# A change to a kernel

A Trainium2 kernel in raw Bass. Each change is traced through the code before it is run; then its result is given, and at the end why.

## The inputs

From the reference program:

~~~python
kernel_name = 'mk_decoder_preln_d1_seqx_r4_1e4f9d'
~~~

The reference program's inputs, by name, type and shape:

~~~text
x: float32 [2, 512, 1024]
ctx_4096: float32 [2, 1024, 1024]
L0_attn_q_codes: int32 [1024, 4096]
L0_attn_q_scales: float32 [8, 4096]
L0_attn_k_codes: int32 [1024, 1024]
L0_attn_k_scales: float32 [8, 1024]
L0_attn_v_codes: int32 [1024, 1024]
L0_attn_v_scales: float32 [8, 1024]
L0_attn_o_codes: int32 [4096, 1024]
L0_attn_o_scales: float32 [32, 1024]
L0_xattn_x1_scale: float32 [1]
L0_xattn_x1_zp: float32 [1]
L0_xattn_x2_scale: float32 [1]
L0_xattn_x2_zp: float32 [1]
L0_ffn_weight: float32 [1024, 1024]
~~~

## The kernel

This version passes the check below. Parts that the changes do not touch are left out, as marked.

~~~python
from contextlib import ExitStack
import numpy as np
import concourse.bass as bass
from concourse import mybir
ALU = mybir.AluOpType
ACT = mybir.ActivationFunctionType
AX_X = mybir.AxisListType.X
F32 = mybir.dt.float32
F16 = mybir.dt.float16
BF16 = mybir.dt.bfloat16
I32 = mybir.dt.int32
P = 128
B, S, D = 2, 512, 1024
NH, NKV, HD, GS = 32, 8, 128, 128
RF = NH // NKV
TT = B * S // P
TB = S // P
KB = D // P
CTX = 1024
NB = D // S
EPS = 1e-5
LN_AT_ONCE = 4
CODE_ZERO = 8.0
SOFT_SCALE = float(HD) ** -0.5
MASKED = -1e30
QMAX = 255.0
Q_MID = 128.0
ROUND = 1.5 * 2.0 ** 23
H_UP = 2.0 ** 10
W_UP = 2.0 ** 12
P_UP = 2.0 ** 15
O_UP = 2.0 ** 6
F_UP = 2.0 ** 14
PIECE = 512
CHUNK = 8 * PIECE
KV_CHUNKS = 4
KV_TILES = 8 * KV_CHUNKS
ROPE_KV = KV_TILES // 2
FIRST_PIECES = 8 * (KV_CHUNKS + 1)
N_PIECES = 8 * (KV_CHUNKS + 2 * NKV)
SLOTS = B * RF
N_SLOTS = NKV * SLOTS
O_LAG = TB + 1
SLOT_PIECES = {
# ... lines 45 to 51 left out
NEXT_FROM = 3
Q_AHEAD = 2
def slot_pieces(i, first, last):
    out, at = [], 0
    for s in range(SLOTS):
        for what in SLOT_PIECES.get(s, []):
            if what[0] == "Q" and s >= NEXT_FROM and last:
                continue
            if s == i and not (what[0] == "Q" and s < NEXT_FROM and first):
                out.append((at, what))
            at += 1
    return out
def piece_at(what, last=False):
    return next(at for s in range(SLOTS) for at, w in slot_pieces(s, False, last) if w == what)
CTX_GROUPS = B * KB // 4
PER_BODY = 16
BODY_BASE = FIRST_PIECES - 2
START = ([("roots", 0), ("norm", 0), ("norm", 1), ("constants", 0), ("norm", 2), ("norm", 3)]
# ... lines 70 to 74 left out
SCORE_UNITS = [[(3, 0)], [(2, 0), (0, 384)], [(1, 0)]]
SCORE_AT = {3: 0, 2: 512, 0: 896, 1: 1024}
SCORE_COL = {3: 0, 2: 1, 0: 2, 1: 3}
PROB_UNITS = [[(0, 0)], [(1, 0), (3, 384)], [(2, 0)]]
PROB_AT = {0: 0, 1: 512, 3: 896, 2: 1024}
PROB_W = 1280
UNIT_AT = [0, 512, 1024]
UNIT_W = [512, 512, 256]
BY_ACT = (0, 2, 3, 4)
BY_DVE = (1, 5, 6, 7)
def build(nc, x_in, ctx_in, codes, scales, q_scales, q_scalars, ffn_w, rope_cos, rope_sin, ident_in, mask_in, out):
    with ExitStack() as ctx:
        def sb(name, shape, dt):
            return ctx.enter_context(nc.sbuf_tensor(name, shape, dt))
        def psum(name):
            return ctx.enter_context(nc.psum_tensor(name, [P, 2, 512], F32))
        def sem(name):
            return ctx.enter_context(nc.semaphore(name))
# ... lines 93 to 101 left out
        q_sb = sb("q_sb", [P, 2, S], F16)
        rot = sb("rot", [P, S], F32)
# ... lines 104 to 116 left out
        row_sum = sb("row_sum", [P, 4], F32)
        row_inv = sb("row_inv", [P, 4], F32)
        scal = sb("scal", [P, 10], F32)
        ones_b = sb("ones_b", [P, P], BF16)
        ctx_raw = sb("ctx_raw", [P, S], F32)
        sums = sb("sums", [P, 8], F32)
        def words(t, pattern, rows):
            return t.rearrange(pattern).bitcast(F32).rearrange("p (r n) -> p r n", r=rows)
# ... lines 125 to 132 left out
        q_acc, q_part = wa32[:, 2, 0:S], [wa32[:, 2, S:2 * S], wa32[:, 3, 0:S]]
# ... lines 134 to 143 left out
        def bw_T(k0, k1, l):
            place, first = bw_place[k0 // 3]
            return place[:, k0 - first:k1 - first, l, :]
        BW_RUNS = [[(0, 3), (3, 4)], [(4, 6), (6, 8)]]
        def i2_tile(m):
            return i2_place[(m // 2) % 2][:, m // 4, m % 2, :]
        proj_ps, score_ps, probT_ps, out_ps = psum("proj_ps"), psum("score_ps"), psum("probT_ps"), psum("out_ps")
# ... lines 151 to 161 left out
        norm_ready = sem("norm_ready")
        h_turned = sem("h_turned")
        h_hi = sem("h_hi")
        h_ready = sem("h_ready")
        q_scale_landed = sem("q_scale_landed")
        q_scale_ready = sem("q_scale_ready")
        q_done = sem("q_done")
        q_taken = sem("q_taken")
        q_summed = sem("q_summed")
        q_added = sem("q_added")
        proj_done = sem("proj_done")
        proj_swapped = sem("proj_swapped")
        proj_read = sem("proj_read")
        sin_done = sem("sin_done")
        rope_summed = sem("rope_summed")
        rope_hi = sem("rope_hi")
        proj_ready = sem("proj_ready")
        s_done = sem("s_done")
        max_raw = sem("max_raw")
        max_ready = sem("max_ready")
        exp_done = sem("exp_done")
        inv_ready = sem("inv_ready")
        norm_done = sem("norm_done")
        t_done = sem("t_done")
# ... lines 186 to 196 left out
        ctx_shifted = sem("ctx_shifted")
        ctx_ready = sem("ctx_ready")
# ... lines 199 to 228 left out
        def piece_region(what):
            kind, a, b = what
            return (w_a, (2 * a + b) * PIECE) if kind == "Q" else (w_b, (TB * a + b) * PIECE)
        def body_base(g):
            return g * PER_BODY + BODY_BASE
        def cut_index(g, what):
            return g * (TB * NB) + (8 * KV_CHUNKS + TB * what[1] + what[2])
        def q_free(g, i, what):
            return (g if i >= NEXT_FROM else g - 1) * (SLOTS * KB) + (RF + what[1] + 1) * KB
        def first_and_last(g):
            return isinstance(g, int) and g == 0, isinstance(g, int) and g == NKV - 1
        def each_group(eng, body):
            body(0)
            with eng.Fori(1, CTX_GROUPS + 1) as g:
                body(g, True)
            with eng.Fori(CTX_GROUPS + 1, NKV - 1) as g:
                body(g)
            body(NKV - 1)
        def ctx_half(g, i):
            q = (g - 1) * SLOTS + i
            dst = i2_place[i // 4][:, bass.ds(g - 1, 1), (i // 2) % 2, (i % 2) * S:(i % 2 + 1) * S]
            return q, dst.rearrange("p a n -> p (a n)")
        block = ctx.enter_context(nc.Block())
        @block.sync
        def _(sp):
            def load_piece(n, r):
                sp.dma_start(stage_c[:, r, :], codes[bass.ds(n, 1), :, :].rearrange("a p n -> (a p) n"))\
                    .then_inc(stage_landed[r], 16)
                sp.dma_start(stage_s[:, r, :],
                             scales[bass.ds(n, 1), :].broadcast_to([P, PIECE])).then_inc(stage_landed[r], 16)
# ... lines 259 to 264 left out
            with sp.Fori(1, N_PIECES // 2) as m:
                for r in range(2):
                    sp.wait_ge(piece_done, m * 2 + (r - 1))
                    load_piece(m * 2 + r, r)
            sp.wait_ge(q_done, KB * N_SLOTS)
            for t in range(KB):
                if t >= 3:
# ... lines 272 to 278 left out
        def _(pe):
            def three_products(o, stat, mov, first, last):
                pe.matmul(o, stat(0), mov(0), start=first, stop=False)
                pe.matmul(o, stat(0), mov(1), start=False, stop=False)
                return pe.matmul(o, stat(1), mov(0), start=False, stop=last)
# ... lines 284 to 298 left out
            def turn_h(t):
                pe.wait_ge(norm_ready, t + 1)
                if t >= 3:
                    pe.wait_ge(h_ready, 2 * t - 4)
                for u in range(2):
                    for k in range(4):
                        mm = pe.transpose(h_banks[t % 3][:, u, k * P:(k + 1) * P],
                                          hn[:, t % 4, (4 * u + k) * P:(4 * u + k + 1) * P], ident[:, :])
                    mm.then_inc(h_turned, 1)
            def kv_tile(n):
                c, j = divmod(n, 8)
                w = (w_a, w_b)[c % 2]
                if c < 2:
                    head, tok = j % RF, (j // RF) * S
                    proj_tile(n, n % 2, (w, head * KB * P), True, tok, (piece_done, 8 * c + 2 * head + 2))
                else:
                    proj_tile(n, n % 2, (w, 0), False, j * P, (piece_done, 8 * c + 8))
# ... lines 316 to 328 left out
            def q_block(p, i, g, kb):
# ... lines 330 to 337 left out
                if kb < 2:
                    if isinstance(p, int) and p == 0:
                        pe.wait_ge(proj_swapped, KV_TILES - 1 + kb)
                        pe.wait_ge(proj_read, KV_TILES - 1 + kb)
# ... lines 342 to 346 left out
                    pe.wait_ge(q_summed, p * 4 + (BY_DVE.index(kb - 2) + 1))
                col = h * KB * P + kb * P
                for l in range(2):
                    mm = pe.matmul(proj_ps[:, kb % 2, :], w_a[:, 0, col:col + P], hT[:, l, kb, b * S:(b + 1) * S],
                                   start=l == 0, stop=l == 1)
                mm.then_inc(q_done, 1)
            def scores(p, i, g, u):
                b, r = i // RF, (3 * i + u) % 2
                if u == 0:
                    pe.wait_ge(proj_ready, p + (ROPE_KV + 1))
                if not (isinstance(p, int) and 3 * p + u < 2):
                    pe.wait_ge(exp_done, p * 3 + (u - 1))
                for qb, off in SCORE_UNITS[u]:
                    w = (qb + 1) * P
                    o = score_ps[:, r, off:off + w]
                    q = [q_sb[:, l, qb * P:(qb + 1) * P] for l in range(2)]
                    k = [k_sb[:, bass.ds(g, 1), l, b * S:b * S + w].rearrange("p a t -> p (a t)") for l in range(2)]
                    pe.matmul(o, q[0], k[0], start=True, stop=False)
                    pe.matmul(score_ps[:, r, off + w - P:off + w], ident_b[:, :], mask_b[:, :],
                              start=False, stop=False)
                    pe.matmul(o, q[0], k[1], start=False, stop=False)
                    mm = pe.matmul(o, q[1], k[0], start=False, stop=True)
                mm.then_inc(s_done, 1)
            def turn(p, i, u):
                r = (3 * i + u) % 2
                if u == 0:
                    pe.wait_ge(norm_done, p + 1)
                if not (isinstance(p, int) and 3 * p + u < 2):
                    pe.wait_ge(probT_ready, p * 3 + (u - 1))
                for kb, off in PROB_UNITS[u]:
                    for qb in range(kb, TB):
                        mm = pe.transpose(probT_ps[:, r, off + (qb - kb) * P:off + (qb - kb + 1) * P],
                                          prob[:, SCORE_AT[qb] + kb * P:SCORE_AT[qb] + (kb + 1) * P], ident[:, :])
                mm.then_inc(t_done, 1)
            def weigh(p, i, g, r):
                b = i // RF
                pe.wait_ge(probT_ready, p * 3 + 3)
                order = [(0, 0, 0), (0, 0, 1)] + [(kb, l, m) for kb in range(1, TB) for l, m in ((0, 0), (0, 1), (1, 0))]
                for kb, l, m in order + [(0, 1, 0)]:
                    w = (TB - kb) * P
                    mm = pe.matmul(out_ps[:, r, kb * P:S],
                                   v_sb[:, bass.ds(g, 1), l, b * TB + kb, :].rearrange("p a d -> p (a d)"),
                                   probT[:, m, PROB_AT[kb]:PROB_AT[kb] + w],
                                   start=(kb, l, m) == (0, 0, 0), stop=(kb, l, m) == (0, 1, 0))
                mm.then_inc(pv_done, 1)
            def o_tile(g, i, k, r, heads):
                t = (2 * (i - O_LAG) + k) % 16
                b, nh, tb = t // 8, (t // 4) % 2, t % 4
                back = (i - O_LAG) // RF
                if k == 0 and 0 in heads:
                    pe.wait_ge(ao_ready, g * SLOTS + RF * (back + 1))
                    if b == 0:
                        lastg = isinstance(g, int) and (g if i >= O_LAG else g - 1) == NKV - 1
                        gb = g if i >= O_LAG else g - 1
                        pe.wait_ge(piece_done, body_base(gb) + (piece_at(("O", nh, RF - 1), lastg) + 1))
                for h in heads:
                    mm = three_products(out_ps[:, r, :], lambda l: ao[:, b, h, l, tb * P:(tb + 1) * P],
                                        lambda l: w_b[:, l, (nh * RF + h) * PIECE:(nh * RF + h + 1) * PIECE],
                                        h == 0, h == RF - 1)
                if RF - 1 in heads:
                    mm.then_inc(o_done, 1)
            def out_bank(i, use):
                return (3 * i + use) % 2
            def wait_out_bank(p, use):
                small = isinstance(p, int)
                if use == 0 and not (small and p < 2):
                    pe.wait_ge(ao_ready, min(p - 1, N_SLOTS) if small else p - 1)
                if use == 1 and not (small and p <= O_LAG):
                    pe.wait_ge(o_added, p * 2 + (-2 * O_LAG))
                if use == 2:
                    pe.wait_ge(o_added, p * 2 + (1 - 2 * O_LAG))
            def slot(g, i, after_o=lambda k: None):
                p = g * SLOTS + i
                known = isinstance(p, int)
                prev = (g, i - 1) if i else (g - 1, SLOTS - 1)
                ahead = (g, i + Q_AHEAD) if i < SLOTS - Q_AHEAD else (g + 1, i + Q_AHEAD - SLOTS)
                has_prev = not (known and (p == 0 or p > N_SLOTS))
                has_scores = not (known and p >= N_SLOTS)
                has_ahead = not (known and p >= N_SLOTS - Q_AHEAD)
                has_o = not (known and p < O_LAG)
                def next_blocks(*kbs):
                    if has_ahead:
                        for kb in kbs:
                            q_block(p + Q_AHEAD, ahead[1], ahead[0], kb)
                if has_prev:
                    turn(p - 1, prev[1], 0)
                    turn(p - 1, prev[1], 1)
                if has_scores:
                    scores(p, i, g, 0)
                    scores(p, i, g, 1)
                if has_prev:
                    turn(p - 1, prev[1], 2)
                if known and p == N_SLOTS - 1:
                    column_sums()
                next_blocks(0, 1)
                if has_o:
                    wait_out_bank(p, 0)
                    o_tile(g, i, 0, out_bank(i, 0), (0, 1))
                next_blocks(2, 3)
                if has_scores:
                    scores(p, i, g, 2)
                if has_o:
                    o_tile(g, i, 0, out_bank(i, 0), (2, 3))
                    after_o(0)
                next_blocks(4, 5)
                if has_prev:
                    wait_out_bank(p, 1)
                    weigh(p - 1, prev[1], prev[0], out_bank(i, 1))
                next_blocks(6, 7)
                if has_o:
                    wait_out_bank(p, 2)
                    o_tile(g, i, 1, out_bank(i, 2), range(RF))
                    after_o(1)
            def column_sums():
                pe.wait_ge(scal_ready, 1)
                pe.wait_ge(ctx_ready, 2 * B * KB)
                pe.wait_ge(q_summed, 4 * N_SLOTS)
                for b in range(B):
                    for h in range(NB):
                        if b:
                            pe.wait_ge(cc_ready, h + 1)
                        for k in range(KB):
                            mm = pe.matmul(proj_ps[:, h, :], ones_b[:, :], i2_tile(b * KB + k)[:, h * S:(h + 1) * S],
                                           start=(k == 0), stop=(k == KB - 1))
                        mm.then_inc(col_summed, 1)
            def turn_weights(t):
                pe.wait_ge(wf_ready, t + 1)
                banks = (score_ps, proj_ps)[t % 2]
                if t == 1:
                    pe.wait_ge(cc_ready, B * NB)
                if t >= 2:
                    pe.wait_ge(wf_split, 2 * t - 2)
                for u in range(2):
                    for k in range(4):
                        mm = pe.transpose(banks[:, u, k * P:(k + 1) * P],
                                          wf_out[:, t % 2, (4 * u + k) * P:(4 * u + k + 1) * P], ident[:, :])
                    mm.then_inc(wf_turned, 1)
            def turn_i1(t):
                pe.wait_ge(i1_ready, t + 1)
                if t >= 1:
                    pe.wait_ge(i1T_ready, t)
                i1_ps = probT_ps[:, 0, :].bitcast(BF16)
                for k in range(KB):
                    mm = pe.transpose(i1_ps[:, k * P:(k + 1) * P], i1[:, t % 2, k * P:(k + 1) * P], ident_b[:, :])
                mm.then_inc(i1_turned, 1)
# ... lines 492 to 504 left out
            def turn_h3(t):
                pe.wait_ge(h3_ready, t + 1)
                for u in range(2):
                    if t == 0:
                        pe.wait_ge(o_added, 2 * N_SLOTS)
                    else:
                        pe.wait_ge(h3_split, 2 * t - 1 + u)
                    for k in range(4):
                        mm = pe.transpose(out_ps[:, u, k * P:(k + 1) * P],
                                          h3[t % 2][:, (4 * u + k) * P:(4 * u + k + 1) * P], ident[:, :])
                    mm.then_inc(h3_turned, 1)
            def dense(t):
                pe.wait_ge(h3_split, 2 * t + 2)
                for h in range(NB):
                    if t >= 1:
                        pe.wait_ge(y_ready, 2 * t - 1 + h)
                    for k in range(KB):
                        mm = three_products(proj_ps[:, h, :], lambda l: h3_T[:, t % 2, l, k, :],
                                            lambda l: bw_T(k, k + 1, l)[:, 0, h * S:(h + 1) * S], k == 0, k == KB - 1)
                    mm.then_inc(ffn_done, 1)
            for p in range(Q_AHEAD):
                for kb in range(KB):
                    q_block(p, p, 0, kb)
            def body(g, with_ctx=False):
                for i in range(SLOTS):
                    slot(g, i)
# ... lines 531 to 544 left out
        def _(act):
            act.dma_start(ident[:, :], ident_in).then_inc(const_landed, 16)
            act.dma_start(swapped[:, 0:P], mask_in).then_inc(const_landed, 16)
            act.dma_start(cos_t[:, :], rope_cos).then_inc(const_landed, 16)
            act.dma_start(sin_t[:, :], rope_sin).then_inc(const_landed, 16)
            act.dma_start(scal[:, 0:4], q_scalars.broadcast_to([P, 4])).then_inc(scal_landed, 16)
            n_root = [0]
            def next_roots(k):
                n_root[0] += 1
                act.wait_ge(var_ready, n_root[0])
                act.activation(root[:, 1, 0:k], root[:, 0, 0:k], ACT.Sqrt).then_inc(root_ready, 1)
            def piece(n, r, region, free=None):
                w, col = region
                act.wait_ge(piece_scaled, n + 1)
                if free is not None:
                    act.wait_ge(*free)
                act.activation(w[:, 0, col:col + PIECE], stage_s[:, r, :], ACT.Copy, scale=W_UP)\
                    .then_inc(piece_hi, 1)
            def swap(src, rope_n):
                if rope_n is not None:
                    act.wait_ge(rope_summed, rope_n)
                act.activation(swapped[0:64, :], src[64:128, :], ACT.Copy)
                act.activation(swapped[64:128, :], src[0:64, :], ACT.Copy).then_inc(proj_swapped, 1)
            def rope_part(n_rope, dst, free=None):
                act.wait_ge(rope_summed, n_rope + 1)
                if free is not None:
                    act.wait_ge(*free)
                act.activation(dst, rot[:, :], ACT.Copy).then_inc(rope_hi, 1)
            def h_part(t):
                for u in range(2):
                    act.wait_ge(h_turned, 2 * t + u + 1)
                    act.activation(hT[:, 0, 4 * u:4 * u + 4, t * P:(t + 1) * P],
                                   h_banks[t % 3][:, u, :].rearrange("p (k t) -> p k t", k=4), ACT.Copy, scale=H_UP)\
                        .then_inc(h_hi, 1)
            def kv_piece(m):
                c, j = divmod(m, 8)
                piece(m, m % 2, ((w_a, w_b)[c % 2], j * PIECE), (proj_done, 8 * (c - 1)) if c >= 2 else None)
# ... lines 582 to 618 left out
            def q_swap(p):
                act.wait_ge(q_summed, p * 4 + 4)
                swap(q_acc, p + 16)
            def q_hi(p, first):
                rope_part(p + 16, q_sb[:, 0, :], None if first else (s_done, p * 3))
            def probT_part(p, i, u):
                r = (3 * i + u) % 2
                act.wait_ge(t_done, p * 3 + (u + 1))
                if u == 0 and not (isinstance(p, int) and p == 0):
                    act.wait_ge(pv_done, p)
                act.activation(probT[:, 0, UNIT_AT[u]:UNIT_AT[u] + UNIT_W[u]], probT_ps[:, r, 0:UNIT_W[u]],
                               ACT.Copy, scale=P_UP).then_inc(probT_hi, 1)
            def exps(p, i, u):
                r = (3 * i + u) % 2
                act.wait_ge(max_ready, p * 2 + (1 if u < 2 else 2))
                if u == 0 and not (isinstance(p, int) and p == 0):
                    act.wait_ge(t_done, p * 3)
                for qb, off in SCORE_UNITS[u]:
                    w, c = (qb + 1) * P, SCORE_COL[qb]
                    ins = act.activation(prob[:, SCORE_AT[qb]:SCORE_AT[qb] + w], score_ps[:, r, off:off + w], ACT.Exp,
                                         bias=neg_max[:, c:c + 1], scale=SOFT_SCALE,
                                         accum_out=row_sum[:, c:c + 1])
                ins.then_inc(exp_done, 1)
            def cut_piece(g, at, what):
                if isinstance(g, int) and g == 0:
                    free = (proj_done, KV_TILES)
                elif what[1] == 0:
                    free = (o_done, g * 16 + (-4))
                else:
                    free = (o_done, g * 16)
                piece(cut_index(g, what), at % 2, piece_region(what), free)
            def slot(g, i, with_ctx=False):
# ... lines 651 to 657 left out
                has_ahead = not (known and p >= N_SLOTS - Q_AHEAD)
                def q_takes(*kbs):
                    if has_ahead:
                        for kb in kbs:
                            q_take(p + Q_AHEAD, (i + Q_AHEAD) % SLOTS, kb)
                if has_prev:
                    probT_part(p - 1, pi, 0)
                    probT_part(p - 1, pi, 1)
                if has_next:
                    q_swap(p + 1)
                if with_ctx:
                    q, _ = ctx_half(g, i)
                    tile = ctx_rows[bass.ds((g - 1) * 4 + i // 2, 1), :, (i % 2) * S:(i % 2 + 1) * S]
                    act.dma_start(ctx_raw[:, :], tile.rearrange("a p n -> (a p) n")).then_inc(ctx_landed, 16)
                if has_prev:
                    probT_part(p - 1, pi, 2)
                q_takes(0)
                if has_scores:
                    exps(p, i, 0)
                q_takes(2)
                if has_scores:
                    exps(p, i, 1)
                q_takes(3)
                if has_next:
                    q_hi(p + 1, False)
                if has_scores:
                    exps(p, i, 2)
                    for at, what in slot_pieces(i, first, last):
                        if what[0] == "O":
                            cut_piece(g, at, what)
                q_takes(4)
                if with_ctx:
                    act.wait_ge(ctx_landed, q * 16 + 16)
                    act.activation(ctx_raw[:, :], ctx_raw[:, :], ACT.Identity, scale=scal[:, 5:6],
                                   bias=scal[:, 3:4]).then_inc(ctx_scaled, 1)
                if not has_next and has_scores:
                    weight_sums(0)
                    weight_sums(1)
                if has_prev:
                    pb = pi // RF
                    act.wait_ge(pv_done, p)
                    if not (known and p - 1 < SLOTS):
                        act.wait_ge(o_done, g * 16 + (8 * pb - 8) if i else g * 16 - 12)
                    act.activation(ao[:, pb, pi % RF, 0, :], out_ps[:, (3 * i + 1) % 2, :], ACT.Copy,
                                   scale=O_UP / P_UP).then_inc(ao_hi, 1)
            for kb in BY_ACT:
# ... lines 704 to 706 left out
            for kb in BY_ACT:
                q_take(1, 1, kb)
            def body(g, with_ctx=False):
                for i in range(SLOTS):
                    slot(g, i, with_ctx)
            def weight_sums(t):
                act.wait_ge(wf_landed[t % 3], 16 * (t // 3 + 1))
                if t >= 2:
                    act.wait_ge(wf_diff, t - 1)
                act.activation(wf_sign[t % 2], wf_raw[t % 3], ACT.Abs, accum_out=sums[:, t % 2:t % 2 + 1])\
                    .then_inc(own_act, 1)
                act.wait_ge(own_act, t + 1)
                act.activation(wf_sign[t % 2], wf_raw[t % 3], ACT.Sign).then_inc(wf_abs, 1)
            def weight_hi(t):
                for u in range(2):
                    act.wait_ge(wf_turned, 2 * t + u + 1)
                    for k0, k1 in BW_RUNS[u]:
                        a, b = (k0 - 4 * u) * P, (k1 - 4 * u) * P
                        ins = act.activation(bw_T(k0, k1, 0)[:, :, t * P:(t + 1) * P],
                                             (score_ps, proj_ps)[t % 2][:, u, a:b].rearrange("p (k t) -> p k t", t=P),
                                             ACT.Copy, scale=F_UP)
                    ins.then_inc(wf_hi, 1)
            def x1_scale(t):
                act.wait_ge(x1_normed, t + 1)
                act.activation(xn[t % 2], xn[t % 2], ACT.Identity, scale=scal[:, 4:5],
                               bias=scal[:, 1:2]).then_inc(x1_scaled, 1)
            def x1_sum(t):
                act.wait_ge(x1_shifted, t + 1)
                if t >= 2:
                    act.wait_ge(i1_turned, t - 1)
                act.activation(i1[:, t % 2, :], xn[t % 2], ACT.Identity, scale=1.0,
                               accum_out=sums[:, 4 + t % 2:5 + t % 2]).then_inc(i1_ready, 1)
            def i1_T_part(t):
                act.wait_ge(i1_turned, t + 1)
                act.activation(i1_T[:, t % 2, :, :].rearrange("p k t -> p (k t)"),
                               probT_ps[:, 0, :].bitcast(BF16), ACT.Copy).then_inc(i1T_ready, 1)
            def h3_part(t):
                for u in range(2):
                    act.wait_ge(h3_turned, 2 * t + u + 1)
                    act.activation(h3_T[:, t % 2, 0, 4 * u:4 * u + 4, :],
                                   out_ps[:, u, :].rearrange("p (k t) -> p k t", k=4), ACT.Copy, scale=H_UP)\
                        .then_inc(h3_hi, 1)
# ... lines 749 to 773 left out
        def _(pool):
            def sine(n_rope, n):
                pool.wait_ge(proj_swapped, n + 1)
                pool.tensor_tensor(swapped[:, :], swapped[:, :], sin_t[:, :], ALU.mult).then_inc(sin_done, 1)
            def norm(qb):
                at, w, col = SCORE_AT[qb], (qb + 1) * P, SCORE_COL[qb]
                return pool.tensor_tensor(prob[:, at:at + w], prob[:, at:at + w],
                                          row_inv[:, col:col + 1].broadcast_to([P, w]), ALU.mult)
            pool.wait_ge(const_landed, 16 * 4)
            for n in range(16):
                sine(n, n)
            def q_add(p, j):
                pool.wait_ge(q_taken, p * 4 + (j + 2))
                if j == 1:
                    pool.wait_ge(q_added, p * 3 + 1)
                else:
                    pool.wait_ge(q_summed, p * 4 + (1 if j == 0 else 2))
                pool.tensor_tensor(q_acc, q_acc, q_part[j % 2], ALU.add).then_inc(q_added, 1)
            for j in range(3):
                q_add(0, j)
            sine(16, KV_TILES)
            for j in range(3):
                q_add(1, j)
            def body(g, with_ctx=False):
                for i in range(SLOTS):
                    p = g * SLOTS + i
                    has_ahead = not (isinstance(p, int) and p >= N_SLOTS - Q_AHEAD)
                    if not (isinstance(p, int) and p >= N_SLOTS - 1):
                        sine(p + 17, p + (KV_TILES + 1))
                    if has_ahead:
                        q_add(p + Q_AHEAD, 0)
                        q_add(p + Q_AHEAD, 1)
                    pool.wait_ge(inv_ready, p * 2 + 1)
                    for qb in (3, 2, 0):
                        norm(qb)
                    if has_ahead:
                        q_add(p + Q_AHEAD, 2)
                    pool.wait_ge(inv_ready, p * 2 + 2)
                    norm(1).then_inc(norm_done, 1)
            each_group(pool, body)
            for t in range(KB + 1):
                if t < KB:
                    pool.wait_ge(wf_abs, t + 1)
                    pool.tensor_scalar(wf_raw[t % 3], wf_raw[t % 3], 1.0, -1.0, ALU.min, ALU.max)\
                        .then_inc(wf_clipped, 1)
                if t >= 1:
                    pool.wait_ge(wf_diff, t)
                    pool.tensor_tensor(wf_out[:, (t - 1) % 2, :], wf_out[:, (t - 1) % 2, :], wf_raw[(t - 1) % 3],
                                       ALU.add).then_inc(wf_ready, 1)
        @block.vector
        def _(dve):
            chain = [0]
            def then_own(ins):
                chain[0] += 1
                ins.then_inc(own, 1)
                dve.wait_ge(own, chain[0])
            n_root = [0]
            def row_stats(c, t):
                for h in range(NB):
                    ins = dve.bn_stats(stats[:, c, h, :], x_acc[:, t, h * S:(h + 1) * S])
                return ins
            def row_roots(k, last):
# ... lines 836 to 846 left out
                then_own(dve.tensor_tensor(root[:, 3, 0:k], root[:, 3, 0:k], root[:, 2, 0:k], ALU.mult))
            def normalise(dst, t, c):
                return dve.tensor_scalar(dst, x_acc[:, t, :], mean_var[:, c, 0:1], root[:, 3, c:c + 1],
                                         ALU.subtract, ALU.mult)
            def q_codes(n, r, region, free):
                w, col = region
                dve.wait_ge(stage_landed[r], (n - r) * 16 + 32)
                dve.wait_ge(*free)
                dve.tensor_scalar(w[:, 0, col:col + PIECE], stage_c[:, r, :], -CODE_ZERO, None, ALU.add)\
                    .then_inc(piece_done, 1)
            def piece_scale(n, r):
                dve.wait_ge(stage_landed[r], (n - r) * 16 + 32)
                dve.scalar_tensor_tensor(stage_s[:, r, :], stage_c[:, r, :], -CODE_ZERO, stage_s[:, r, :],
                                         ALU.add, ALU.mult).then_inc(piece_scaled, 1)
            def piece_lo(n, r, region):
                w, col = region
                dve.wait_ge(piece_hi, n + 1)
                dve.scalar_tensor_tensor(w[:, 1, col:col + PIECE], stage_s[:, r, :], W_UP, w[:, 0, col:col + PIECE],
                                         ALU.mult, ALU.subtract).then_inc(piece_done, 1)
            def rope_cos(n_rope, src):
                if not (isinstance(n_rope, int) and n_rope == 0):
                    dve.wait_ge(proj_ready, n_rope)
                dve.tensor_tensor(rot[:, :], src, cos_t[:, :], ALU.mult).then_inc(proj_read, 1)
            def rope_sum(n, n_rope):
                dve.wait_ge(sin_done, n_rope + 1)
                dve.wait_ge(proj_read, n + 1)
                dve.tensor_tensor(rot[:, :], rot[:, :], swapped[:, :], ALU.add).then_inc(rope_summed, 1)
            def rope_lo(n_rope, hi, lo):
                dve.wait_ge(rope_hi, n_rope + 1)
                dve.tensor_tensor(lo, rot[:, :], hi, ALU.subtract).then_inc(proj_ready, 1)
            def q_scales_of(g, i):
                col = (i % RF) * KB
                dve.tensor_scalar(q_scale_now[:, i % 2, :],
                                  q_scale[:, bass.ds(g, 1), col:col + KB].rearrange("p a k -> p (a k)"),
                                  W_UP, None, ALU.mult).then_inc(q_scale_ready, 1)
            def kv_pieces(ms):
                for m in ms:
                    piece_scale(m, m % 2)
                for m in ms:
                    piece_lo(m, m % 2, ((w_a, w_b)[m // 8 % 2], m % 8 * PIECE))
            def kv_part(n):
                c, j = divmod(n, 8)
                if c < 2:
                    head, tok = c * RF + j % RF, (j // RF) * S
                    dve.wait_ge(proj_swapped, n + 1)
                    rope_cos(n, proj_ps[:, n % 2, :])
                    rope_sum(n, n)
                    rope_lo(n, k_sb[:, head, 0, tok:tok + S], k_sb[:, head, 1, tok:tok + S])
                else:
                    dve.wait_ge(proj_swapped, n + 1)
                    dve.scalar_tensor_tensor(
                        v_sb[:, (c - 2) * RF:(c - 1) * RF, 1, j, :],
                        proj_ps[:, n % 2, :].rearrange("p (h d) -> p h d", h=RF), 1.0 / (H_UP * W_UP),
                        v_sb[:, (c - 2) * RF:(c - 1) * RF, 0, j, :], ALU.mult, ALU.subtract)\
                        .then_inc(proj_read, 1)
            def h_stats(first):
                for c in range(TB):
                    dve.wait_ge(x_landed[first + c], 16)
                    ins = row_stats(c, first + c)
                row_roots(TB, ins)
            def h_norm(t):
                if t >= TB:
                    dve.wait_ge(h_turned, 2 * (t - TB) + 2)
                normalise(hn[:, t % TB, :], t, t % TB).then_inc(norm_ready, 1)
            def h_split(t):
                for u in range(2):
                    dve.wait_ge(h_hi, 2 * t + u + 1)
                    dve.scalar_tensor_tensor(hT[:, 1, 4 * u:4 * u + 4, t * P:(t + 1) * P],
                                             h_banks[t % 3][:, u, :].rearrange("p (k t) -> p k t", k=4), H_UP,
                                             hT[:, 0, 4 * u:4 * u + 4, t * P:(t + 1) * P],
                                             ALU.mult, ALU.subtract).then_inc(h_ready, 1)
            def constants(_):
                dve.wait_ge(const_landed, 16 * 4)
                dve.tensor_copy(ident_b[:, :], ident[:, :])
                dve.tensor_copy(mask_b[:, :], swapped[:, 0:P])
# ... lines 922 to 948 left out
            def q_sum_block(p, i, kb):
                dve.wait_ge(q_done, p * KB + (kb + 1))
                if kb == 1:
                    dve.wait_ge(q_scale_ready, p + 1)
                    dve.wait_ge(q_taken, p * 4 + 1)
                elif kb == 7:
                    dve.wait_ge(q_summed, p * 4 + 3)
                else:
                    dve.wait_ge(q_added, p * 3 + (kb - 3))
                dve.scalar_tensor_tensor(q_acc, proj_ps[:, kb % 2, :], q_scale_now[:, i % 2, kb:kb + 1], q_acc,
                                         ALU.mult, ALU.add).then_inc(q_summed, 1)
            def q_cos(p):
                dve.wait_ge(q_summed, p * 4 + 4)
                rope_cos(p + 16, q_acc)
            def q_sum(p):
                rope_sum(p + KV_TILES, p + 16)
            def q_lo(p):
                rope_lo(p + 16, q_sb[:, 0, :], q_sb[:, 1, :])
            def probT_lo(p, i, u):
                at, w = UNIT_AT[u], UNIT_W[u]
                dve.wait_ge(probT_hi, p * 3 + (u + 1))
                dve.scalar_tensor_tensor(probT[:, 1, at:at + w], probT_ps[:, (3 * i + u) % 2, 0:w], P_UP,
                                         probT[:, 0, at:at + w], ALU.mult, ALU.subtract).then_inc(probT_ready, 1)
            def maxima(p, i, units):
                cols = []
                for u in units:
                    dve.wait_ge(s_done, p * 3 + (u + 1))
                    for qb, off in SCORE_UNITS[u]:
                        c = SCORE_COL[qb]
                        cols.append(c)
                        ins = dve.tensor_reduce(neg_max[:, c:c + 1], score_ps[:, (3 * i + u) % 2, off:off + (qb + 1) * P],
                                                AX_X, ALU.max)
                ins.then_inc(max_raw, 1)
                dve.wait_ge(max_raw, p * 2 + (1 if 0 in units else 2))
                lo, hi = min(cols), max(cols) + 1
                dve.tensor_scalar(neg_max[:, lo:hi], neg_max[:, lo:hi], -SOFT_SCALE, None, ALU.mult)\
                    .then_inc(max_ready, 1)
            def o_add(p, i, k):
                t = (2 * (i - O_LAG) + k) % 16
                tb, nh = TB * (t // 8) + t % 4, (t // 4) % 2
                dve.wait_ge(o_done, p * 2 + (k + 1 - 2 * O_LAG))
                xs = x_acc[:, tb, nh * S:(nh + 1) * S]
                dve.scalar_tensor_tensor(xs, out_ps[:, (3 * i + 2 * k) % 2, :], 1.0 / (O_UP * W_UP), xs,
                                         ALU.mult, ALU.add).then_inc(o_added, 1)
            def slot(g, i, after_o=lambda k: None, with_ctx=False):
                p = g * SLOTS + i
                known = isinstance(p, int)
                pi = (i - 1) % SLOTS
                first, last = first_and_last(g)
                has_prev = not (known and (p == 0 or p > N_SLOTS))
                has_scores = not (known and p >= N_SLOTS)
                has_next = not (known and p >= N_SLOTS - 1)
                has_o = not (known and p < O_LAG)
                has_ahead = not (known and p >= N_SLOTS - Q_AHEAD)
                def q_sum_blocks(*kbs):
                    if has_ahead:
                        for kb in kbs:
                            q_sum_block(p + Q_AHEAD, (i + Q_AHEAD) % SLOTS, kb)
                pieces = slot_pieces(i, first, last) if has_scores else []
                to_cut = [(body_base(g) + at, at % 2, what) for at, what in pieces if what[0] == "O"]
                plain = [(body_base(g) + at, at % 2, what) for at, what in pieces if what[0] == "Q"]
                if has_next:
                    q_cos(p + 1)
                if has_prev:
                    probT_lo(p - 1, pi, 0)
                    probT_lo(p - 1, pi, 1)
                if has_scores:
                    maxima(p, i, (0, 1))
                q_sum_blocks(1)
                if has_prev:
                    probT_lo(p - 1, pi, 2)
                if not (known and p >= N_SLOTS - Q_AHEAD - 1):
                    q_scales_of(g if i < SLOTS - Q_AHEAD - 1 else g + 1, (i + Q_AHEAD + 1) % SLOTS)
                if has_next:
                    q_sum(p + 1)
                for n, r, what in to_cut:
                    piece_scale(n, r)
                if known and p == N_SLOTS - 1:
                    column_part()
                if has_scores:
                    dve.wait_ge(exp_done, p * 3 + 2)
                    dve.reciprocal(row_inv[:, 0:3], row_sum[:, 0:3]).then_inc(inv_ready, 1)
                    maxima(p, i, (2,))
                if has_next:
                    q_lo(p + 1)
                if has_scores:
                    dve.wait_ge(exp_done, p * 3 + 3)
                    dve.reciprocal(row_inv[:, 3:4], row_sum[:, 3:4]).then_inc(inv_ready, 1)
                if has_o:
                    o_add(p, i, 0)
                    after_o(0)
                q_sum_blocks(5)
                for n, r, what in to_cut:
                    piece_lo(cut_index(g, what), r, piece_region(what))
                if with_ctx:
                    q, dst = ctx_half(g, i)
                    dve.wait_ge(ctx_scaled, q + 1)
                    dve.tensor_scalar(ctx_raw[:, :], ctx_raw[:, :], 0.0, ROUND, ALU.max, ALU.add)\
                        .then_inc(ctx_shifted, 1)
                    dve.wait_ge(ctx_shifted, q + 1)
                    dve.tensor_scalar(dst, ctx_raw[:, :], ROUND + QMAX, ROUND + Q_MID, ALU.min, ALU.subtract)\
                        .then_inc(ctx_ready, 1)
                if known and p == N_SLOTS - 1:
                    weight_diff(0)
                    weight_diff(1)
                if has_prev:
                    dve.wait_ge(ao_hi, p)
                    dve.scalar_tensor_tensor(ao[:, pi // RF, pi % RF, 1, :], out_ps[:, (3 * i + 1) % 2, :],
                                             O_UP / P_UP, ao[:, pi // RF, pi % RF, 0, :],
                                             ALU.mult, ALU.subtract).then_inc(ao_ready, 1)
                q_sum_blocks(6, 7)
                for n, r, what in plain:
                    q_codes(n, r, piece_region(what), (q_done, q_free(g, i, what)))
                if has_o:
                    o_add(p, i, 1)
                    after_o(1)
            for kb in BY_DVE:
                q_sum_block(0, 0, kb)
            q_cos(0)
            q_scales_of(0, 2)
            q_sum(0)
            q_lo(0)
            for kb in BY_DVE:
                q_sum_block(1, 1, kb)
            def body(g, with_ctx=False):
                for i in range(SLOTS):
                    slot(g, i, with_ctx=with_ctx)
            def weight_diff(t):
                col = t % 2
                if t >= 2:
                    dve.wait_ge(wf_turned, 2 * t - 2)
                dve.wait_ge(wf_abs, t + 1)
                then_own(dve.tensor_scalar(sums[:, 2 + col:3 + col], sums[:, col:col + 1], 1.0 / D, None, ALU.mult))
                dve.wait_ge(wf_clipped, t + 1)
                dve.scalar_tensor_tensor(wf_out[:, col, :], wf_sign[col], sums[:, 2 + col:3 + col], wf_raw[t % 3],
                                         ALU.mult, ALU.subtract).then_inc(wf_diff, 1)
            def weight_lo(t):
                for u in range(2):
                    dve.wait_ge(wf_hi, 2 * t + u + 1)
                    for k0, k1 in BW_RUNS[u]:
                        a, b = (k0 - 4 * u) * P, (k1 - 4 * u) * P
                        cols = slice(t * P, (t + 1) * P)
                        ins = dve.scalar_tensor_tensor(
                            bw_T(k0, k1, 1)[:, :, cols],
                            (score_ps, proj_ps)[t % 2][:, u, a:b].rearrange("p (k t) -> p k t", t=P), F_UP,
                            bw_T(k0, k1, 0)[:, :, cols], ALU.mult, ALU.subtract)
                    ins.then_inc(wf_split, 1)
            def column_part():
                for b in range(B):
                    for h in range(NB):
                        dve.wait_ge(col_summed, b * NB + h + 1)
                        dve.tensor_scalar(cc[:, b, h * S:(h + 1) * S], proj_ps[:, h, :], scal[:, 8:9], scal[:, 6:7],
                                          ALU.add, ALU.mult).then_inc(cc_ready, 1)
            def x1_norm(t, c):
                normalise(xn[t % 2], t, c).then_inc(x1_normed, 1)
            def x1_quant(t):
                dve.wait_ge(x1_scaled, t + 1)
                then_own(dve.tensor_scalar(xn[t % 2], xn[t % 2], 0.0, ROUND, ALU.max, ALU.add))
                dve.tensor_scalar(xn[t % 2], xn[t % 2], ROUND + QMAX, ROUND + Q_MID,
                                  ALU.min, ALU.subtract).then_inc(x1_shifted, 1)
            def x2_part(t):
                b = t // TB
# ... lines 1111 to 1122 left out
            def h3_norm(t):
                normalise(h3[t % 2], t, 0).then_inc(h3_ready, 1)
            def h3_lo(t):
                for u in range(2):
                    dve.wait_ge(h3_hi, 2 * t + u + 1)
                    dve.scalar_tensor_tensor(h3_T[:, t % 2, 1, 4 * u:4 * u + 4, :],
                                             out_ps[:, u, :].rearrange("p (k t) -> p k t", k=4), H_UP,
                                             h3_T[:, t % 2, 0, 4 * u:4 * u + 4, :],
                                             ALU.mult, ALU.subtract).then_inc(h3_split, 1)
            def y_part(t, h):
                dve.wait_ge(ffn_done, 2 * t + h + 1)
                xs = x_acc[:, t, h * S:(h + 1) * S]
                dve.scalar_tensor_tensor(xs, proj_ps[:, h, :], 1.0 / (H_UP * F_UP), xs, ALU.mult, ALU.add)\
                    .then_inc(y_ready, 1)
# ... lines 1137 to 1169 left out
def _pairs_apart(w):
    r, n = w.shape
    return w.reshape(r, n // HD, HD // 2, 2).transpose(0, 1, 3, 2).reshape(r, n)
def _stream(q, k, v, o, rows):
    q, k = _pairs_apart(q), _pairs_apart(k)
    def heads(w, h, half):
        t = w[:, h * HD:(h + 1) * HD].reshape(KB, rows, HD)[half * 4:half * 4 + 4]
        return t.transpose(1, 0, 2).reshape(rows, PIECE)
# ... lines 1178 to 1192 left out
def _rope_tables():
    e = np.arange(0, HD, 2, dtype=np.float32) / np.float32(HD)
    inv = (1.0 / (10000.0 ** e.astype(np.float64)).astype(np.float32)).astype(np.float32)
    f = inv[:, None] * np.arange(S, dtype=np.float32)[None, :]
    undo = np.float32(1.0 / (H_UP * W_UP))
    c = np.cos(f.astype(np.float64)).astype(np.float32) * undo
    s = np.sin(f.astype(np.float64)).astype(np.float32) * undo
    return np.concatenate([c, c]), np.concatenate([-s, s])
def kernel(**inputs):
# ... lines 1202 to 1224 left out
    args = [nc.dram_tensor(k, v.shape, mybir.dt.from_np(v.dtype), kind="ExternalInput").ap()
            for k, v in arrays.items()]
    out = nc.dram_tensor("out_0_dram", (B, S, D), F32, kind="ExternalOutput").ap()
# ... lines 1228 to 1231 left out
~~~

## The check

Each version is built for the chip and then run in the instruction-level simulator with its race detector on. The run must end, and the outputs must be finite and agree with the reference within bounds. A version can fail by a data race, a semaphore race, a deadlock, NaN or inf, wrong values, a read of memory that it has not written, or a refusal by the build. The simulator fills memory that was never written with NaN and refuses most reads of bytes that still belong to an earlier tile.

## Change 1, to the kernel above

~~~diff
--- before.py
+++ after.py
@@ -434,11 +434,11 @@
                 if has_scores:
                     scores(p, i, g, 0)
                     scores(p, i, g, 1)
-                if has_prev:
-                    turn(p - 1, prev[1], 2)
                 if known and p == N_SLOTS - 1:
                     column_sums()
                 next_blocks(0, 1)
+                if has_prev:
+                    turn(p - 1, prev[1], 2)
                 if has_o:
                     wait_out_bank(p, 0)
                     o_tile(g, i, 0, out_bank(i, 0), (0, 1))
@@ -682,10 +682,11 @@
                     q_hi(p + 1, False)
                 if has_scores:
                     exps(p, i, 2)
+                q_takes(4)
+                if has_scores:
                     for at, what in slot_pieces(i, first, last):
                         if what[0] == "O":
                             cut_piece(g, at, what)
-                q_takes(4)
                 if with_ctx:
                     act.wait_ge(ctx_landed, q * 16 + 16)
                     act.activation(ctx_raw[:, :], ctx_raw[:, :], ACT.Identity, scale=scal[:, 5:6],
@@ -1007,10 +1008,11 @@
                 pieces = slot_pieces(i, first, last) if has_scores else []
                 to_cut = [(body_base(g) + at, at % 2, what) for at, what in pieces if what[0] == "O"]
                 plain = [(body_base(g) + at, at % 2, what) for at, what in pieces if what[0] == "Q"]
+                if has_prev:
+                    probT_lo(p - 1, pi, 0)
                 if has_next:
                     q_cos(p + 1)
                 if has_prev:
-                    probT_lo(p - 1, pi, 0)
                     probT_lo(p - 1, pi, 1)
                 if has_scores:
                     maxima(p, i, (0, 1))
~~~

### Trace

1. The hunks.
   - Hunk 1, PE `slot`: `turn(p - 1, prev[1], 2)` moves below `column_sums()` and `next_blocks(0, 1)`. It touches `probT_ps`, `prob`, `norm_done`, `probT_ready` and `t_done`, and now sits behind the waits of `column_sums` (`scal_ready`, `ctx_ready`, `q_summed`, `cc_ready`) and of `q_block`.
   - Hunk 2, ACT `slot`: `q_takes(4)` moves above the `cut_piece` loop. It touches `q_taken` and `proj_ps`, against `piece_hi` and `w_b`.
   - Hunk 3, DVE `slot`: `probT_lo(p - 1, pi, 0)` moves above `q_cos(p + 1)`. It touches `probT`, `probT_ps`, `probT_ready`, `rot` and `proj_read`.

2. Hunk 1, a middle slot, p = 20. PE now issues turns 0 and 1 of slot 19, scores 0 and 1, blocks 0 and 1 of slot 22, then turn 2. Can a block 0 or 1 need something that follows turn 2? Part of `q_block` is left out. The bank use printed in `proj_ps[:, kb % 2, :]` means that banks 0 and 1 were last read for blocks 6 and 7 of slot 21, by DVE `q_sum_blocks(6, 7)` in slot 19. The DVE work of slot 19 does not need turn 2 of slot 19, which PE runs in slot 20. On the printed lines nothing cycles here.

3. Buffers for the moved turn: it waits `probT_ready >= p * 3 + (u - 1)`, with its p = 19 and u = 2, so 58. That is unit 0's low part, whose `probT_ps` bank it reuses. `prob` is protected by ACT's `act.wait_ge(t_done, p * 3)` before `exps` of unit 0: at p = 20 this is 60, which turn 2 itself supplies. Exp unit 0 starts later, yet `scores(..., 2)` still comes after turn 2 on PE, so its `exp_done >= 61` can be met.

4. First trips: at p = 0 `has_prev` is false and the moved line is skipped. At p = 1 turn 2 waits `probT_ready >= 1`, supplied by the DVE's first `probT_lo`. These slots get past the move.

5. Last scoring slot, p = 63 (g = 7, i = 7): `N_SLOTS` is 64, `known` is true because `body(NKV - 1)` passes an int, `has_ahead` is false and `has_prev` is true. PE now runs scores 0 and 1, then `column_sums()`, then turn 2 of slot 62. Its opening waits are `scal_ready` 1, `ctx_ready` 16 and `q_summed` 256. The last is reached when slot 63's blocks are summed, during slot 61, so that one is satisfied. For b = 0 it increments `col_summed` to 2. For b = 1, h = 0 it stops at `pe.wait_ge(cc_ready, h + 1)`, that is 1.

6. Who raises `cc_ready` to 1? Only `column_part()` on DVE in the printed code. In DVE slot 63 the order is `probT_lo(62, 6, 0)`, `probT_lo(62, 6, 1)`, `maxima(..., (0, 1))`, then `probT_lo(p - 1, pi, 2)`, and only later `if known and p == N_SLOTS - 1: column_part()`. The unit 2 call executes `dve.wait_ge(probT_hi, p * 3 + (u + 1))` with p = 62: 189.

7. `probT_hi` 189 comes from ACT `probT_part(62, 6, 2)`, which waits `t_done >= 189`. `t_done` is incremented once per `turn`: turns 0 and 1 of slot 62 give 187 and 188, and 189 is turn 2. PE holds turn 2 behind `column_sums`. So PE waits for DVE, DVE for ACT, and ACT for PE. Could some engine run past its wait? The Trainium skill describes each engine as having its own instruction stream, and it says that TensorE pulls only LDWEIGHTS ahead while MATMULs stay in program order; a transpose is a MATMUL, so turn 2 cannot slip ahead of the blocked matmuls. The cycle is closed on every schedule. In the order before the change, turn 2 was issued before `column_sums`, so ACT and DVE could move on to `column_part`.

8. Hunk 2: `q_take` is left out. Block 4 is issued on PE after scores 2 and `o_tile(..., (2, 3))`. Its O weights are awaited at `0 in heads`, before scores 2, whose exp already preceded the cuts. So block 4 needs no cut of the same slot, and `q_takes(4)` can run first. DVE's `piece_lo` waits `piece_hi`, so a later cut only delays it.

9. Hunk 3: `probT_lo` unit 0 needs `probT_hi`, hence turn 0 and `norm_done` of the previous slot. Pool's norm there needs nothing from `q_cos(p + 1)`. ACT's `q_swap` follows its first two `probT_part` calls and needs `q_summed` and `rope_summed` from earlier work. `rot` is still written behind the `proj_ready` wait, and no new cycle forms.

10. Weighing: hunks 2 and 3 are harmless on the printed lines. Hunk 1 is sound until p = 63, where `cc_ready`, `probT_hi` and `t_done` form a certain three-engine cycle. No race or bad read was found before it. The forecast is a hang in the last group.

Verdict before the run: it deadlocks (chance of passing: 3 in 100).

### Result

The version deadlocked.

~~~text
DeadlockException: Deadlock detected!
simulate(): machine quiescent with 64 timeline(s) still parked — deadlock:
  core 0 I-104: parked on SemWait { wait: SyncWait { sync_type: semaphore, id: 163, ant_name: Some("wf_ready"), wait_mode: sem_ge_imm, wait_value: Some(1), wait_reg: None }, receive_overhead_ns: 0 }
  core 0 I-12740: parked on SemWait { wait: SyncWait { sync_type: semaphore, id: 142, ant_name: Some("probT_hi"), wait_mode: sem_ge_imm, wait_value: Some(189), wait_reg: None }, receive_overhead_ns: 7 }
  core 0 I-4965: parked on SemWait { wait: SyncWait { sync_type: semaphore, id: 156, ant_name: Some("cc_ready"), wait_mode: sem_ge_imm, wait_value: Some(1), wait_reg: None }, receive_overhead_ns: 29 }
[cut]
~~~

## Trying a fix

Steps 5 to 7 found this fault: the I-12740 line shows `probT_hi` short of 189 and the I-4965 line `cc_ready` short of 1, two of the three waits of that cycle. The `wf_ready` line is likely downstream. `column_sums()` has to follow turn 2.

~~~diff
--- before.py
+++ after.py
@@ -435,9 +435,9 @@
                     scores(p, i, g, 0)
                     scores(p, i, g, 1)
-                if known and p == N_SLOTS - 1:
-                    column_sums()
                 next_blocks(0, 1)
                 if has_prev:
                     turn(p - 1, prev[1], 2)
+                if known and p == N_SLOTS - 1:
+                    column_sums()
                 if has_o:
                     wait_out_bank(p, 0)
~~~

Turn 2 of slot 62 now raises `t_done` to 189 before `column_sums()` waits for `cc_ready`, so ACT and DVE can reach `column_part()`. At p = 63 `has_ahead` is false, so PE regains its old order there; earlier slots keep the moved turn. No count or buffer changes. The remaining risk is a fault in the tail that the hang hid, or a race resting on left-out waits of `q_block` or `q_take`. Passing is the likelier result. Chance of passing: 90 in 100.

The patched version passed the check.

The run confirms that putting `column_sums()` behind turn 2 cures the hang, and it showed no fault in the tail; the patched version was not run on a chip. All that is given up is the moved turn's place after `column_sums()` at p = 63. Blocks 0 and 1 still precede turn 2 at p = 1 to 61; from p = 62 on `has_ahead` is false and PE's order is the old one. No run tested hunks 2 and 3 alone. Moving `column_part()` above DVE's unit 2 `probT_lo` would likely do too, untested.

## Why change 1 failed

The deciding rule comes from the code: a wait may not precede, on its own engine, an instruction its increment depends on. Before the change, turn 2 stood before `column_sums()` and kept that rule.

A chip would hang too (not run). The Trainium skill's TensorE page keeps MATMULs in program order and lets only LDWEIGHTS be pulled ahead, and a transpose is a MATMUL.

The trace in hindsight. The forecast was right. Steps 5 to 7 decided it, and their counts of 187, 188 and 189 for `t_done` hold.

Step 5 is false in one number: "`ctx_ready` 16". The code waits `2 * B * KB` = 2 * 2 * 8 = 32, which groups 1 to 4 supply with eight halves each. The cycle does not depend on it. Step 1 also lists `norm_done` for the moved turn, but `turn` waits on it only when `u == 0`, so turn 2 does not touch it; nothing rests on that either.

Steps 2 and 8 rested partly on the left-out bodies of `q_block` and `q_take`. The failing run got as far as `column_sums()`, so the moved turn did not stop PE in earlier slots. The patched version leaves turn 2 after `next_blocks(0, 1)` and keeps hunks 2 and 3, and it passed.

To carry over. When an instruction is moved past a helper that waits on another engine, follow that wait's increment back through each engine's program order, in the last special-cased trip too, and check that the chain does not need the moved instruction.
